# A change to a kernel

A Trainium2 kernel in raw Bass. Each change is traced through the code before it is run; then its result is given, and at the end why.

## The inputs

From the reference program:

~~~python
kernel_name = 'mk_conv_preact_d4_conv_nchw384_r2_eb9fee'
~~~

The reference program's inputs, by name, type and shape:

~~~text
x: float32 [2, 192, 64, 64]
L0_conv_w_qkv: float32 [576, 192]
L0_conv_w_dw3: float32 [576, 1, 3, 3]
L0_conv_w_dw5: float32 [576, 1, 5, 5]
L0_conv_w_dw7: float32 [576, 1, 7, 7]
L0_conv_w_pconv: float32 [576, 1728]
L0_conv_w_proj: float32 [192, 192]
L0_conv_temperature: float32 [8, 1, 1]
L0_conv_attn_scales: float32 [3]
L1_conv_w_qkv: float32 [576, 192]
L2_conv_W_proj: float32 [416, 192]
L2_conv_b_proj: float32 [416]
L2_conv_A_log: float32 [192, 16]
L2_conv_D: float32 [192]
L2_conv_dt_bias: float32 [192]
L2_conv_W_out: float32 [192, 192]
L2_conv_b_out: float32 [192]
L3_conv_w: float32 [192, 1, 7, 7]
L3_conv_b: float32 [192]
~~~

## The kernel

This version passes the check below. Parts that the changes do not touch are left out, as marked.

~~~python
import concourse.bass as bass
from concourse import mybir
from contextlib import ExitStack
F32 = mybir.dt.float32
BF16 = mybir.dt.bfloat16
F16 = mybir.dt.float16
ALU = mybir.AluOpType
ACT = mybir.ActivationFunctionType
AX = mybir.AxisListType.X
B, C, H, W = 2, 192, 64, 64
HW = H * W
HC = C // 2
QKV = 3 * C
HD = 24
HH = HC // HD
EPS_GN = 1e-5
BH = 2 * B
NT = 3
KS = [3, 5, 7]
PHASES = 32
BLOCKS = 128
TAPROWS = 56
YS = 3
MD = 3 * PHASES
# ... lines 25 to 28 left out
SHIFTED = [0, 1, 2, 5, 6, 7]
BP = 8
UPB = BP // 2
NBATCH = QKV // (2 * BP)
NK = 14
NBLK = B * PHASES
# ... lines 35 to 38 left out
class Arena:
    def __init__(self, mem, size):
        self.mem, self.size, self.at = mem, size, 0
    def take(self, *dims):
        n = 1
        for d in dims:
            n *= d
        v = self.mem[:, self.at:self.at + n]
        self.at += n
        assert self.at <= self.size, (self.at, self.size)
        if len(dims) == 2:
            v = v.rearrange("p (a b) -> p a b", a=dims[0])
        if len(dims) == 3:
            v = v.rearrange("p (a b c) -> p a b c", a=dims[0], b=dims[1])
        return v
    def take16(self, *dims, dt=BF16):
        n = 1
        for d in dims:
            n *= d
        v = self.mem[:, self.at:self.at + n // 2].bitcast(dt)
        self.at += n // 2
        assert self.at <= self.size
        if len(dims) == 2:
            v = v.rearrange("p (a b) -> p a b", a=dims[0])
        if len(dims) == 3:
            v = v.rearrange("p (a b c) -> p a b c", a=dims[0], b=dims[1])
        return v
# ... lines 66 to 69 left out
def linear(nc, out, wa, wc, o0, t, src, n0, n):
    last = None
    if t < 2:
        lo = 64 * t
        nc.tensor.matmul(out, wa[:, o0:o0 + 128], src[:, t, n0:n0 + n], start=True, stop=False)
        return nc.tensor.matmul(out, wc[lo:lo + 64, o0:o0 + 128], src[lo:lo + 64, 2, n0:n0 + n], start=False, stop=True)
    for b in range(B):
        lo = 64 * b
        nc.tensor.matmul(out[lo:lo + 64], wa[:, o0 + 128:o0 + 192], src[:, b, n0:n0 + n], start=True, stop=False)
    for b in range(B):
        lo = 64 * b
        last = nc.tensor.matmul(out[lo:lo + 64], wc[lo:lo + 64, o0 + 128:o0 + 192], src[lo:lo + 64, 2, n0:n0 + n],
                                start=False, stop=True)
    return last
def build(nc, inp, out):
    with ExitStack() as ctx:
        SIZE = 53100
        mem = ctx.enter_context(nc.sbuf_tensor("mem", [128, SIZE], F32))
        ps = ctx.enter_context(nc.psum_tensor("ps", [128, 8, 512], F32))
        n_sem = [0]
        def sem(name):
            n_sem[0] += 1
            return ctx.enter_context(nc.semaphore(f"{name}_{n_sem[0]}"))
# ... lines 93 to 99 stand in the diff
        sem.norm = ([sem("norm_x_loaded") for _ in range(NT)], sem("norm_consts"), sem("norm_moments"),
                    sem("norm_vector_chain"), sem("norm_averaged"), sem("norm_rooted"), sem("norm_var_ready"),
                    [sem("norm_tile_done") for _ in range(NT)])
        def dram(name, shape):
            return nc.dram_tensor(name, shape, F32).ap()
        base_d = nc.dram_tensor("base_phases", [QKV, TAPROWS, PITCH0], F16).ap()
        d_dram = nc.dram_tensor("depthwise_out", [PHASES, 3 * QKV, 4 * BLOCKS], F16).ap()
        planes_d = nc.dram_tensor("l3_planes", [B, C, TAPROWS, 2 * PLANE], F16).ap()
        conv_d = dram("l3_conv", [B, C, HW])
        x2 = dram("x_after_1", [B, C, HW])
        xin = inp["x"].rearrange("b c h w -> b c (h w)")
        xout = out.rearrange("b c h w -> b c (h w)")
        ar = Arena(mem, SIZE)
        ident = ar.take(128)
        gacc = ar.take(BH, 3 * HC)
        attn_w = ar.take(BH, HC)
        stats = ar.take(NT * 8, 6)
        keep = ar.at
        def fresh():
            a = Arena(mem, SIZE)
# ... lines 120 to 126 stand in the diff
        keep = ar.at
        layer0_attention(nc, sem, fresh(), ps, inp, vall, ident, gacc, attn_w, xin, xt, stats)
        x2_stored = layer1(nc, sem, fresh(), ps, inp, xt, x2, ident, gacc, attn_w, stats)
        layer2(nc, sem, fresh(), ps, inp, xt, x2, x2_stored, ident, stats)
        layer3(nc, sem, fresh(), ps, inp, xt, xout, planes_d, conv_d, stats)
def group_norm(nc, sem, ar, ps, inp, layer, ident, xt, x_dram=None, dst=None, phased=None, apply=True,
               more_sp=None, more_pool=None, ready_stats=None):
    gm = ar.take(2 * 192)
    stats = ar.take(NT * 8, 6)
    mv = ar.take(NT, 2)
    sq = ar.take(NT, 1)
    gst = ar.take(NT, 2)
    var = ar.take(NT)
    msq = ar.take(NT)
# ... lines 141 to 145 left out
    before = sem.norm_steps[0]
    steps = (NT * 8 if ready_stats is None else 0) + NT + 1 + 4 + 7
    sem.norm_steps[0] = before + steps
    stats = stats if ready_stats is None else ready_stats
    dst = xt if dst is None else dst
    L = layer
    def by_phase(t, r):
        return (phased[:, t, :].rearrange("p (f r y x) -> p f r y x", f=8, r=4, y=16)[:, :, r],
                xt[:, t, :].rearrange("p (y r x f) -> p f r y x", y=16, r=4, x=8)[:, :, r])
    with nc.Block() as block:
        @block.sync
        def _(sp):
            if x_dram is not None:
                for t in range(NT):
                    for p0, b, c0, n in pieces(t):
                        sp.dma_start(xt[p0:p0 + n, t, :], x_dram[b, c0:c0 + n, :]).then_inc(loaded[t], 16)
            if L == 0:
                sp.dma_start(ident, inp["ident"]).then_inc(consts, 16)
            sp.dma_start(gm, inp["gmat"]).then_inc(consts, 16)
            if more_sp is not None:
                more_sp(sp)
        if more_pool is not None:
            @block.gpsimd
            def _(pool):
                more_pool(pool)
        @block.vector
        def _(dve):
# ... lines 173 to 177 left out
            for t in range(NT):
                if x_dram is not None:
                    dve.wait_ge(loaded[t], 16 * len(pieces(t)))
                for k in range(8 if ready_stats is None else 0):
                    last = nc.vector.bn_stats(stats[:, t * 8 + k, :], xt[:, t, 512 * k:512 * k + 512])
                    last.then_inc(chain, 1)
# ... lines 184 to 192 left out
            nc.vector.tensor_tensor(mv[:, :, 1], mv[:, :, 1], sq[:, :, 0], ALU.add).then_inc(stat_done, 1)
# ... lines 194 to 207 left out
            if phased is not None:
                for t in range(2):
                    for r in range(4):
                        o, x = by_phase(t, r)
                        nc.vector.tensor_scalar(o, x, rs[:, t:t + 1], nb[:, t:t + 1], ALU.mult, ALU.add).then_inc(normed[t], 1)
            elif apply:
                nc.vector.tensor_scalar(dst[:, 0], xt[:, 0], rs[:, 0:1], nb[:, 0:1], ALU.mult, ALU.add).then_inc(normed[0], 1)
                nc.vector.tensor_scalar(dst[:, 1], xt[:, 1], rs[:, 1:2], nb[:, 1:2], ALU.mult, ALU.add).then_inc(normed[1], 1)
        @block.tensor
        def _(pe):
            pe.wait_ge(consts, 16 * (L + 2))
            pe.wait_ge(stat_done, L + 1)
            for t in range(NT):
                last = linear(nc, ps[:, t, 0:2], gm[:, 0:192], gm[:, 192:384], 0, t, mv, 0, 2)
            last.then_inc(averaged, 1)
        @block.scalar
        def _(act):
            act.wait_ge(ready, L + 1)
            nc.scalar.activation(sd, var, ACT.Sqrt).then_inc(rooted, 1)
            act.wait_ge(chain, before + steps)
            if phased is not None:
                for r in range(4):
                    o, x = by_phase(2, r)
                    nc.scalar.activation(o, x, ACT.Identity, bias=nb[:, 2:3], scale=rs[:, 2:3]).then_inc(normed[2], 1)
            elif apply:
                nc.scalar.activation(dst[:, 2], xt[:, 2], ACT.Identity, bias=nb[:, 2:3],
                                     scale=rs[:, 2:3]).then_inc(normed[2], 1)
    return rs, nb
def layer0_depthwise(nc, sem, ar, ps, inp, xin, ident, base_d, d_dram):
    xn = ar.take(NT, HW)
    at = ar.at
    raw = ar.take(NT, HW)
    group_norm(nc, sem, ar, ps, inp, 0, ident, raw, x_dram=xin, phased=xn)
    ar.at = at
    NM, NSTB, NWIN, NSTG = 5, 4, 3, 3
# ... lines 243 to 246 left out
    WB = BP * YS * MD
# ... lines 248 to 250 left out
    pw = xn.rearrange("p t n -> p (t n)")[:, 0:NK * QKV].bitcast(F16).rearrange("p (a k n) -> p a k n", a=2, k=NK)
# ... lines 252 to 294 left out
    def edge_taps(n, q):
        size, pitch = 8 * (q + 1), MD + PHASES - 8 * (q + 1)
        at = MD + 16 * (0, 1, 3)[q]
        src = w32[n % 2].rearrange("p (c s) -> p c s", s=TAPS0)[0:64 + TAPROWS, :, at:at + 2 * size]
# ... lines 299 to 308 left out
    with nc.Block() as block:
        @block.sync
        def _(sp):
# ... lines 312 to 331 left out
            def load_windows(n):
                slot, c0 = n % NWIN, 2 * BP * n
# ... lines 334 to 378 left out
        def _(pe):
            def base(m, g):
# ... lines 381 to 384 left out
                c0, x = 128 * m, slice(512 * g, 512 * g + 512)
# ... lines 386 to 390 left out
            def unit(n, k):
# ... lines 392 to 394 left out
                for pair in (2 * k, 2 * k + 1):
                    for o in (1, 0, 2):
                        lo, hi = 8 * (o == 0), BLOCKS - 8 * (o == 2)
                        for i, (a, xa) in enumerate(((0, 0), (1, 0), (0, 1))):
                            for t in range(2):
# ... lines 400 to 403 left out
                                c0 = a * WB + YS * MD * pair + MD * (0, 2, 1)[o]
# ... lines 405 to 420 left out
        def _(act):
            def base(m, g):
                j = 8 * m + g
                for b in range(B):
# ... lines 425 to 428 left out
                    nc.scalar.copy(stb_part(m, g, 0, b), base_psum(m, g, b).rearrange("p (r n) -> p r n", r=4)).then_inc(base_hi, 1)
            def taps(n):
# ... lines 431 to 435 left out
                src, dst = dense_taps(n)
                nc.scalar.copy(dst[0], src).then_inc(w_hi, 1)
                for q in range(3):
                    src, dst = edge_taps(n, q)
                    nc.scalar.copy(dst[0], src).then_inc(w_hi, 1)
            def unit(n, k):
# ... lines 442 to 445 left out
                nc.scalar.copy(stg_part(n, k, 0), dw_psum(u)).then_inc(dw_hi, 1)
# ... lines 447 to 449 left out
            for n in range(NBATCH):
# ... lines 451 to 456 left out
                if n in (PW_AT + 1, PW_AT + 4):
                    h = (n - PW_AT) // 3
                    act.wait_ge(pw_in, 16 * (h + 1))
                    nc.scalar.copy(pw[:, 0, NK // 2 * h:NK // 2 * (h + 1)], pw32).then_inc(pw_hi, 1)
        @block.gpsimd
        def _(pool):
            def shift(m, g):
                if g in SHIFTED:
# ... lines 465 to 467 left out
                    src, dst = grid(stb[0:width(m), (8 * m + g) % NSTB]), grid(ext[0:width(m), SHIFTED.index(g)])
                    if g >= 5:
                        src, dst = src[:, :, :, 0:7], dst[:, :, :, 1:8]
                    else:
                        src, dst = src[:, :, :, 1:8], dst[:, :, :, 0:7]
                    nc.gpsimd.tensor_copy(dst, src).then_inc(ext_done, 1)
            def split_taps(n):
                pool.wait_ge(w_hi, NTAP * (n + 1))
                src, dst = dense_taps(n)
                nc.gpsimd.tensor_tensor(dst[1], src, dst[0], ALU.subtract).then_inc(w_lo, 1)
                for q in range(3):
                    src, dst = edge_taps(n, q)
                    nc.gpsimd.tensor_tensor(dst[1], src, dst[0], ALU.subtract).then_inc(w_lo, 1)
# ... lines 481 to 491 left out
        def _(dve):
            def base(m, g):
                for b in range(B):
                    dve.wait_ge(base_hi, 2 * (8 * m + g) + b + 1)
                    nc.vector.tensor_tensor(stb_part(m, g, 1, b), base_psum(m, g, b).rearrange("p (r n) -> p r n", r=4),
                                            stb_part(m, g, 0, b), ALU.subtract).then_inc(base_lo, 1)
            def unit(n, k):
                u = UPB * n + k
                dve.wait_ge(dw_hi, u + 1)
                nc.vector.tensor_tensor(stg_part(n, k, 1), dw_psum(u), stg_part(n, k, 0), ALU.subtract).then_inc(dw_lo, 1)
# ... lines 502 to 508 left out
            for n in range(NBATCH):
                for k in range(UPB):
                    for m, g in base_before(n, k):
                        base(m, g)
                    unit(n, k)
                if n in (PW_AT + 2, PW_AT + 5):
                    h = (n - PW_AT) // 3
                    dve.wait_ge(pw_hi, h + 1)
                    half = slice(NK // 2 * h, NK // 2 * (h + 1))
                    nc.vector.tensor_tensor(pw[:, 1, half], pw32, pw[:, 0, half], ALU.subtract).then_inc(pw_lo, 1)
def layer0_pointwise(nc, sem, ar, ps, inp, d_dram, gacc, vall):
    NSLOT = 3
    pw = ar.take16(2, NK, QKV, dt=F16)
    dbuf = ar.take16(NSLOT, NK * 1024, dt=F16)
    dbuf = dbuf.rearrange("p s (k n) -> p s k n", k=NK)
    qkv = ar.take(2, 2 * C)
# ... lines 525 to 547 stand in the diff
                    for h in range(2):
# ... lines 549 to 588 stand in the diff
        def _(dve):
            nc.vector.memset(sqsum, 0.0).then_inc(cleared, 1)
            nc.vector.memset(ones, 1.0).then_inc(cleared, 1)
            dve.wait_ge(cleared, 2)
            for i in range(NBLK):
                dve.wait_ge(qkv_out, i + 1)
                if i >= 2:
                    dve.wait_ge(sq_added, i - 1)
# ... lines 597 to 633 stand in the diff
            sp.dma_start(wp[0:HC], inp["wproj0"]).then_inc(wp_loaded, 16)
# ... lines 635 to 704 stand in the diff
    ssq = ar.take(2, BH)
    nrm = ar.take(2, BH)
    rcp = ar.take(2, BH)
    dg = ar.take(BH, HC)
    sc = ar.take(BH, HC)
    bm = ar.take(HH)
    a = ar.take(BH, HD)
    e = ar.take(BH, HD)
    mx = ar.take(BH)
    ones = ar.take(HC)
    temp = ar.take(2)
    scl = ar.take(3)
    tri = ar.take(HD, HD)
    cmp = ar.take(BH * HD, HD)
    eq = ar.take(BH * HD, HD)
    rank = ar.take(BH, HD)
    em = ar.take(BH, HD)
    se = ar.take(BH)
    wsum = ar.take(BH, HD)
    ar.at = at
    (consts, chain, sums, roots, diag_k, bcast, centred, exped) = sem.attention
    P_ = slice(0, HC)
    def bc(v, shape):
        return v.to_broadcast(shape)
    with nc.Block() as block:
        @block.sync
        def _(sp):
            sp.dma_start(bm[P_], inp["head_mask"]).then_inc(consts, 16)
            sp.dma_start(temp[P_], inp["temperature_rows"]).then_inc(consts, 16)
            sp.dma_start(scl[P_], inp["scales_rows"]).then_inc(consts, 16)
            sp.dma_start(tri[P_], inp["tri"]).then_inc(consts, 16)
            if load is not None:
                for t in range(NT):
                    for p0, b, c0, n in pieces(t):
                        sp.dma_start(load[0][p0:p0 + n, t, :], load[1][b, c0:c0 + n, :]).then_inc(load[2], 16)
        @block.tensor
        def _(pe):
            pe.wait_ge(diag_k, layer + 1)
            nc.tensor.matmul(ps[P_, 0, 0:BH * HC], ones[P_, :], dg[P_].rearrange("p a c -> p (a c)"),
                             start=True, stop=True).then_inc(bcast, 1)
        @block.scalar
        def _(act):
            act.wait_ge(sums, layer + 1)
            nc.scalar.activation(nrm[P_], ssq[P_], ACT.Sqrt).then_inc(roots, 1)
            act.wait_ge(centred, layer + 1)
            nc.scalar.activation(e[P_], em[P_], ACT.Exp).then_inc(exped, 1)
        @block.vector
        def _(dve):
# ... lines 753 to 770 left out
            V.tensor_tensor(dg[P_], idb, bc(rcp[P_, 1, :].unsqueeze(2), [HC, BH, HC]), ALU.mult).then_inc(diag_k, 1)
# ... lines 772 to 780 left out
            else:
                step(V.tensor_scalar(a[P_], a[P_], 1.0 / float(HW) ** 0.5, None, ALU.mult))
            step(V.tensor_reduce(mx[P_], a[P_], AX, ALU.max))
            V.tensor_tensor(em[P_], a[P_], bc(mx[P_].unsqueeze(2), [HC, BH, HD]), ALU.subtract).then_inc(centred, 1)
            if layer == 0:
                for b in range(BH):
# ... lines 787 to 791 left out
                    step(V.tensor_tensor(eb, eb, tri[P_], ALU.mult))
                    step(V.tensor_tensor(cb, cb, eb, ALU.add))
                step(V.tensor_reduce(rank[P_], cmp[P_].rearrange("p (b i) j -> p b i j", b=BH), AX, ALU.add))
            dve.wait_ge(exped, layer + 1)
            parts = [HD // 2, HD * 2 // 3, HD * 3 // 4] if layer == 0 else [HD]
            for k, top in enumerate(parts):
                if layer == 0:
                    step(V.tensor_scalar(em[P_], rank[P_], float(top), None, ALU.is_lt))
                    step(V.tensor_tensor(em[P_], em[P_], e[P_], ALU.mult))
                else:
                    step(V.tensor_copy(em[P_], e[P_]))
                step(V.tensor_reduce(se[P_], em[P_], AX, ALU.add))
                step(V.reciprocal(se[P_], se[P_]))
                if layer == 0:
                    step(V.tensor_scalar(se[P_], se[P_], scl[P_, k:k + 1], None, ALU.mult))
                dst = wsum if k == 0 else em
                step(V.tensor_tensor(dst[P_], em[P_], bc(se[P_].unsqueeze(2), [HC, BH, HD]), ALU.mult))
                if k:
                    step(V.tensor_tensor(wsum[P_], wsum[P_], em[P_], ALU.add))
            for b in range(BH):
# ... lines 812 to 837 stand in the diff
            for h in range(4):
                s = slice(1024 * h, 1024 * h + 1024)
                if x_from is not None:
                    if h >= 2:
                        sp.wait_ge(added, q0 + 2 * NT * (h - 1))
# ... lines 843 to 895 stand in the diff
                        act.wait_ge(summed, q0 + NT * k + t + 1)
                        if k:
# ... lines 898 to 931 stand in the diff
    group_norm(nc, sem, ar, ps, inp, 1, ident, xt_, dst=xn, ready_stats=stats)
    ar.at = at
    SRC = [0, 2, 1]
    NB = HW // 128
    xt = ar.take(2, 2 * C)
    xx = ar.take(B * 2, C)
    wqk = ar.take(2, 2 * C)
    tt = ar.take(B * 2, 2 * C)
    wv = ar.take(2, C)
    wload = sem("l1_weights")
    tsum = sem("l1_transposed")
    tout = sem("l1_transposed_out")
    xxsum = sem("l1_xx_sum")
# ... lines 945 to 948 left out
    def parts(b):
# ... lines 950 to 952 left out
    with nc.Block() as block:
        @block.sync
        def _(sp):
            sp.dma_start(wqk[:, 0, :], inp["w1qk"][0:128, :]).then_inc(wload, 16)
            sp.dma_start(wqk[0:64, 1, :], inp["w1qk"][128:192, :]).then_inc(wload, 16)
            sp.dma_start(wv[0:HC], inp["w1v"]).then_inc(wload, 16)
# ... lines 959 to 1003 left out
        def _(act):
            for k in range(NB):
                act.wait_ge(tsum, k + 1)
                nc.scalar.copy(xt[:, k % 2, :], ps[:, k % 2, 0:2 * C]).then_inc(tout, 1)
# ... lines 1008 to 1020 left out
    ar.at = at + 2 * 2 * C + B * 2 * C + 2 * 2 * C + B * 2 * 2 * C + 2 * C
    attention(nc, sem, ar, ps, inp, ident, gacc, attn_w, 1)
    awt = ar.take(BH, HC)
    mm = ar.take(3 * C)
# ... lines 1025 to 1029 left out
    m_out = sem("l1_m_out")
    with nc.Block() as block:
        @block.tensor
        def _(pe):
            for bh in range(BH):
                ins = nc.tensor.transpose(ps[0:HC, 0, bh * HC:(bh + 1) * HC], attn_w[0:HC, bh, :], ident[0:HC, 0:HC])
            ins.then_inc(a_sum, 1)
            pe.wait_ge(a_out, 1)
            for b in range(B):
                for h in range(2):
                    nc.tensor.matmul(ps[:, 1 + b, h * HC:(h + 1) * HC], wv[0:HC, h, 0:128], awt[0:HC, 2 * b + h, :],
                                     start=(h == 0), stop=True, skip_group_check=True)
                    ins = nc.tensor.matmul(ps[64 * b:64 * b + 64, 3 + b, h * HC:(h + 1) * HC], wv[0:HC, h, 128:192],
                                           awt[0:HC, 2 * b + h, :], start=(h == 0), stop=True, skip_group_check=True)
            ins.then_inc(m_sum, 1)
        @block.scalar
        def _(act):
            act.wait_ge(a_sum, 1)
            nc.scalar.copy(awt[0:HC], ps[0:HC, 0, 0:BH * HC].rearrange("p (a c) -> p a c", a=BH)).then_inc(a_out, 1)
            act.wait_ge(m_sum, 1)
            nc.scalar.copy(ma, ps[:, 1:3, 0:C])
            for b in range(B):
                nc.scalar.copy(mc[64 * b:64 * b + 64], ps[64 * b:64 * b + 64, 3 + b, 0:C]).then_inc(m_out, 1)
    return product_block(nc, sem, ar, ps, "l1", xn, mm, (0, C), 2 * C, xt_, stats, x_to=x2)
def layer2(nc, sem, ar, ps, inp, xt, x2, x2_stored, ident, stats):
    xn = xt
    NPR = 2 * C + 64
# ... lines 1057 to 1066 left out
    at = ar.at
# ... lines 1068 to 1070 left out
    ar.at = at
    w16 = [ar.take16(2, NPR, dt=F16) for _ in range(2)]
    x16 = [ar.take16(2 * NT, 512, dt=F16).rearrange("p (s t) n -> p s t n", s=2) for _ in range(2)]
    assert ar.at <= ring_at
    ar.at = ring_at
    stage = ar.take(NT * N_STATE * 128)
    parts = stage.bitcast(BF16).rearrange("p (a n) -> p a n", a=3)
# ... lines 1078 to 1081 left out
    ar.at = at
# ... lines 1083 to 1087 left out
        for dst, src in ((wst[:, 0], inp["w2a"]), (wst[:, 1], inp["w2c"]), (woa, inp["wo2a"]), (woc, inp["wo2c"]),
                          (cols[:, 0:15], inp["cols2"]), (na, inp["alog2"]), (bias_s, inp["bcbias2"])):
# ... lines 1090 to 1094 left out
    norm_at.at = at
    group_norm(nc, sem, norm_at, ps, inp, 2, ident, xt, more_sp=load_weights, more_pool=convert_selector, ready_stats=stats)
# ... lines 1097 to 1102 left out
    x_hi = sem("l2_x_high_part")
    x_lo = sem("l2_x_low_part")
    summed = sem("l2_products_in_psum")
# ... lines 1106 to 1127 left out
    with nc.Block() as block:
        @block.sync
        def _(sp):
            for h in range(2):
                s = slice(2 * CH * h, 2 * CH * h + 2 * CH)
                sp.wait_ge(bcv, 5 * 4 * (h + 1))
                for part in range(3):
                    for b in range(B):
                        for x in range(2):
                            sp.dma_start(bc3[32 * part + 16 * b:32 * part + 16 * b + 16, x, s],
                                         parts[64 * b + 16 * x:64 * b + 16 * x + 16, part, s]).then_inc(moved, 16)
            sp.wait_ge(moved, 16 * 24)
        @block.tensor
        def _(pe):
# ... lines 1142 to 1149 left out
            PASSES = ((0, 0), (1, 0), (0, 1))
            pe.wait_ge(w_hi, 1)
            pe.wait_ge(w_lo, 1)
            for k in range(NK2):
                x = x16[k % 2]
                def bank(i):
# ... lines 1156 to 1191 left out
        def _(act):
            def high(k):
                if k >= 2:
                    act.wait_ge(summed, NOUT * (k - 1))
                nc.scalar.copy(x16[k % 2][:, 0], xn[:, :, 512 * k:512 * k + 512]).then_inc(x_hi, 1)
# ... lines 1197 to 1259 left out
    ar.at = ring_at
# ... lines 1261 to 1283 left out
    py = ps[:, 6:8, :]
# ... lines 1285 to 1402 left out
        def _(pool):
            for t in range(NT):
                for j in range(NCH):
                    if j % 2 == 0:
                        pool.wait_ge(dx_done, 2 * t + j // 2 + 1)
                    for n in range(N):
                        m = count(t, j, n)
                        if n + 2 in POOL_STATES:
                            pool.wait_ge(b_copied, pool_count(t, j, n + 2))
                            nc.gpsimd.tensor_tensor(dbx, dbx, dxs[t % 2][:, bass.ds(j * CH, CH)], ALU.mult).then_inc(dbx_pool, 1)
                        pool.wait_ge(carried, m + 3)
                        pool.wait_ge(c_copied, m + 2)
                        nc.gpsimd.tensor_tensor(hh[:, n % 4, :], hh[:, n % 4, :], cs[:, n % 2, :], ALU.mult).then_inc(hc_pool, 1)
# ... lines 1416 to 1471 left out
    ar.at = at
    bo = cols[:, 0:15].rearrange("p (t k) -> p t k", t=NT)[:, :, 4]
    product_block(nc, sem, ar, ps, "l2", y, wo, (0, 0), C, xt, stats, x_from=x2, x_wait=x2_stored, bias=bo)
def layer3(nc, sem, ar, ps, inp, xt, xout, planes_d, conv_d, stats):
# ... lines 1476 to 1483 left out
    at = ar.at
    win = ar.take16(NW, BP, PITCH, dt=F16)
    end = ar.at
    ar.at = at
    w32 = [ar.take(3 * WC) for _ in range(2)]
    ar.at = max(ar.at, end)
    stg = ar.take(2, 4 * 256)
    tmp = ar.take(HW)
    bias = ar.take(NT)
# ... lines 1493 to 1499 left out
    x_hi = sem("l3_high_part")
    x_lo = sem("l3_low_part")
    columns = sem("l3_mirrored_columns")
    shifted = sem("l3_shifted_planes")
    rows_done = sem("l3_mirrored_rows")
    stored = [sem("l3_planes_stored") for _ in range(NT)]
# ... lines 1506 to 1511 left out
    added = sem("l3_added")
# ... lines 1513 to 1519 left out
    def taps_of(n, q, o, t, a):
        c0 = (n * BP + q) * YS * M3 + o * M3
        return wh[64 * t:64 * t + TAPROWS, a, c0:c0 + M3]
    def bank(n):
        return 2 * (n % 4)
    with nc.Block() as block:
        @block.sync
        def _(sp):
# ... lines 1528 to 1542 left out
            for n in range(NB3):
# ... lines 1544 to 1547 left out
                for t in range(2):
                    for b in range(B):
                        c0 = CB * n + BP * t
# ... lines 1551 to 1616 left out
        def _(pool):
            def grid(v):
                return v.rearrange("p c r h (y x) -> p (c r h) y x", x=8)[:, :, 1:17]
            def taps(i):
                pool.wait_ge(tap_hi, i + 1)
                s = slice(3 * WC * i, 3 * WC * (i + 1))
                q = slice(0, 64 + TAPROWS)
                nc.gpsimd.tensor_tensor(wh[q, 1, s], w32[i % 2][q], wh[q, 0, s], ALU.subtract).then_inc(tap_lo, 1)
            for t in range(NT):
                pool.wait_ge(x_lo, 4 * (t + 1))
                pool.wait_ge(x_hi, 4 * (t + 1))
                k = t % 2
                nc.gpsimd.tensor_copy(grid(pl[:, k, 8:11])[:, :, :, 1:8], grid(pl[:, k, 5:8])[:, :, :, 0:7]).then_inc(shifted, 1)
                nc.gpsimd.tensor_copy(grid(pl[:, k, 11:14])[:, :, :, 0:7], grid(pl[:, k, 0:3])[:, :, :, 1:8]).then_inc(shifted, 1)
                taps(t)
            taps(3)
# ... lines 1633 to 1695 left out
    rows = [(0, p, r) for p in range(8) for r in range(4)]
# ... lines 1697 to 1756 left out
~~~

## The check

Each version is built for the chip and then run in the instruction-level simulator with its race detector on. The run must end, and the outputs must be finite and agree with the reference within bounds. A version can fail by a data race, a semaphore race, a deadlock, NaN or inf, wrong values, a read of memory that it has not written, or a refusal by the build. The simulator fills memory that was never written with NaN and refuses most reads of bytes that still belong to an earlier tile. The race detector takes semaphore waits and drains, with what follows from them, as order. Queue order serves between TensorE's matmuls and transposes, except in the row-tile case below; on another engine it does not order a compute instruction's write after an earlier compute instruction's read, whatever the distance. It also counts as data races, when nothing orders them, two engines on one PSUM bank and 32-partition quadrant, reads included; two matmuls from different row tiles of one tiling mode into one bank and quadrant; and two Pool instructions in which different Q7 cores both read or both write the same 16 partitions, the cores being counted from each operand's start partition. A wait on an engine's compute instruction covers its earlier compute instructions. Most reads of SBUF or PSUM bytes last written under another tensor's name are refused, padding included.

## Change 1, to the kernel above

~~~diff
--- before.py
+++ after.py
@@ -93,7 +93,7 @@
         sem.norm_steps = [0]
         sem.product = [sem(n) for n in ("product_weights_high_part", "product_weights_low_part", "product_x_high_part",
                                         "product_x_low_part", "product_in_psum", "product_added")]
-        sem.product_uses = [0]
+        sem.product_uses = [0, 0]
         sem.attention = [sem(n) for n in ("attn_consts", "attn_chain", "attn_square_sums", "attn_roots", "attn_k_diagonal",
                                           "attn_k_broadcast", "attn_centred", "attn_exp")]
         sem.attention_steps = [0]
@@ -120,7 +120,7 @@
             a.at = keep
             return a
         layer0_depthwise(nc, sem, fresh(), ps, inp, xin, ident, base_d, d_dram)
-        vall = mem[:, SIZE - NBLK * C:SIZE].rearrange("p (k c) -> p k c", c=C)
+        vall = mem[:, SIZE - NT * HW:SIZE].bitcast(F16).rearrange("p (a t n) -> p a t n", a=2, t=NT)
         layer0_pointwise(nc, sem, fresh(), ps, inp, d_dram, gacc, vall)
         ar = fresh()
         xt = ar.take(NT, HW)
@@ -525,23 +525,27 @@
     sq = ar.take(2, 2 * C)
     sqsum = ar.take(B, 2 * C)
     ones = ar.take(1)
-    assert ar.at <= ar.size - NBLK * C
+    assert ar.at <= ar.size - NT * HW
     NJ = PHASES // 2
-    HALF = QKV // 2
     d_loaded = [[sem("l0_depthwise_loaded") for _ in range(2)] for _ in range(NSLOT)]
     acc_done = sem("l0_pconv_done")
+    v_sum = sem("l0_v_in_psum")
+    v_hi = sem("l0_v_high_part")
+    v_lo = sem("l0_v_low_part")
     qkv_out = sem("l0_qkv_in_sbuf")
     gram_sum = sem("l0_gram_in_psum")
     cleared = sem("l0_square_sums_cleared")
     squared = sem("l0_squares")
     sq_added = sem("l0_squares_added")
     norm_sum = sem("l0_square_sums_in_psum")
+    v_tiles = ps[:, 4, :].rearrange("p (b f n) -> p b f n", b=B, f=2)
+    v_rest = ps[:, 5, 0:256].rearrange("p (f n) -> p f n", f=2)
     with nc.Block() as block:
         @block.sync
         def _(sp):
             for j in range(NJ):
                 if j >= NSLOT:
-                    sp.wait_ge(acc_done, 4 * (j - NSLOT + 1))
+                    sp.wait_ge(v_sum, j - NSLOT + 1)
                 for f in range(2):
                     src, dst = d_dram[2 * j + f], dbuf[:, j % NSLOT, :, 512 * f:512 * f + 512]
                     sp.dma_start(dst[:, 0:NK - 1], src[0:128 * (NK - 1)].rearrange("(k p) n -> p k n", p=128)).then_inc(d_loaded[j % NSLOT][f], 16)
@@ -549,40 +553,72 @@
                         sp.dma_start(dst[64 * h:64 * h + 64, NK - 1], src[128 * (NK - 1):3 * QKV]).then_inc(d_loaded[j % NSLOT][f], 16)
         @block.tensor
         def _(pe):
+            PASSES = ((0, 0), (0, 1), (1, 0))
+            def qk_psum(i):
+                return ps[:, i % 4, 0:2 * C]
+            def pixels(i, a, k, rows):
+                j, f, b = i // 4, i // 2 % 2, i % 2
+                c0 = 512 * f + 256 * a + 128 * b
+                return dbuf[rows, j % NSLOT, k, c0:c0 + 128]
+            def vconv(j):
+                if j:
+                    pe.wait_ge(v_lo, j)
+                last = NK - 1
+                for k in range(NK):
+                    d = dbuf[:, j % NSLOT, k].rearrange("p (f a b n) -> p a b f n", f=2, a=2, b=B)
+                    for n, (a, wa) in enumerate(PASSES):
+                        first, final = k == 0 and n == 0, k == last and n == 2
+                        for b in range(B):
+                            rows = slice(64 * b, 64 * b + 64) if k == last else slice(0, 128)
+                            nc.tensor.matmul(v_tiles[:, b], pw[rows, wa, k, 2 * C:2 * C + 128], d[rows, a, b],
+                                             start=(first and b == 0), stop=final, skip_group_check=True)
+                        for b in range(B):
+                            rows = slice(64 * b, 64 * b + 64) if k == last else slice(0, 128)
+                            ins = nc.tensor.matmul(v_rest[64 * b:64 * b + 64], pw[rows, wa, k, 2 * C + 128:3 * C], d[rows, a, b],
+                                                   start=first, stop=final, skip_group_check=True)
+                ins.then_inc(v_sum, 1)
             def pconv(i):
-                j, f, b = i // 4, i // 2 % 2, i % 2
-                if i >= 2:
-                    pe.wait_ge(qkv_out, i - 1)
-                for k in range(NK):
-                    for n, (a, wa) in enumerate(((0, 0), (0, 1), (1, 0))):
-                        for h in range(2):
-                            rows = slice(64 * h, 64 * h + 64) if k == NK - 1 else slice(0, 128)
-                            d = dbuf[rows, j % NSLOT, k, 512 * f + 256 * a + 128 * b:512 * f + 256 * a + 128 * b + 128]
-                            ins = nc.tensor.matmul(ps[:, 2 * (i % 2) + h, 0:HALF], d, pw[rows, wa, k, HALF * h:HALF * h + HALF],
-                                                   start=(k == 0 and n == 0), stop=(k == NK - 1 and n == 2))
-                ins.then_inc(acc_done, 1)
+                if i >= 4:
+                    pe.wait_ge(qkv_out, i - 3)
+                for k in range(NK - 1):
+                    for n, (a, wa) in enumerate(PASSES):
+                        nc.tensor.matmul(qk_psum(i), pixels(i, a, k, slice(0, 128)), pw[:, wa, k, 0:2 * C], start=(k == 0 and n == 0), stop=False)
+            def pconv_last(i):
+                k = NK - 1
+                for n, (a, wa) in enumerate(PASSES):
+                    for m in range(2):
+                        rows = slice(64 * m, 64 * m + 64)
+                        ins = nc.tensor.matmul(qk_psum(i + m), pixels(i + m, a, k, rows), pw[rows, wa, k, 0:2 * C], start=False, stop=(n == 2))
+                        if n == 2:
+                            ins.then_inc(acc_done, 1)
             def gram(i):
                 b, f = i % 2, i // 2
                 x = qkv[:, i % 2, :]
                 pe.wait_ge(qkv_out, i + 1)
                 for h in range(2):
-                    ins = nc.tensor.matmul(ps[0:HC, 4 + b, HC * h:HC * h + HC], x[:, h * HC:(h + 1) * HC], x[:, C + h * HC:C + (h + 1) * HC],
-                                           start=(f == 0 and h == 0), stop=(f == PHASES - 1), skip_group_check=True)
+                    c0 = C * b + HC * h
+                    ins = nc.tensor.matmul(ps[0:HC, 6, c0:c0 + HC], x[:, h * HC:(h + 1) * HC], x[:, C + h * HC:C + (h + 1) * HC],
+                                           start=(i == 0 and h == 0), stop=(f == PHASES - 1), skip_group_check=True)
                 ins.then_inc(gram_sum, 1)
-            for i in range(NBLK):
-                if i % 2 == 0:
-                    j = i // 4
-                    pe.wait_ge(d_loaded[j % NSLOT][i // 2 % 2], 48 * (j // NSLOT + 1))
+            for i in range(0, NBLK, 2):
+                j = i // 4
+                pe.wait_ge(d_loaded[j % NSLOT][i // 2 % 2], 48 * (j // NSLOT + 1))
                 pconv(i)
+                pconv(i + 1)
+                pconv_last(i)
                 if i:
+                    gram(i - 2)
                     gram(i - 1)
+                if i % 4 == 2:
+                    vconv(j)
+            gram(NBLK - 2)
             gram(NBLK - 1)
             pe.wait_ge(sq_added, NBLK)
             for b in range(B):
                 for x in range(2):
                     for h in range(2):
                         c0 = C * x + HC * h
-                        ins = nc.tensor.matmul(ps[0:HC, 6, 4 * x + 2 * b + h:4 * x + 2 * b + h + 1], sqsum[:, b, c0:c0 + HC], ones,
+                        ins = nc.tensor.matmul(ps[0:HC, 7, 4 * x + 2 * b + h:4 * x + 2 * b + h + 1], sqsum[:, b, c0:c0 + HC], ones,
                                                start=(b == 0 and x == 0 and h == 0), stop=True, skip_group_check=True)
             ins.then_inc(norm_sum, 1)
         @block.vector
@@ -597,37 +633,39 @@
                 nc.vector.tensor_tensor(sq[:, i % 2], qkv[:, i % 2], qkv[:, i % 2], ALU.mult).then_inc(squared, 1)
                 dve.wait_ge(squared, i + 1)
                 nc.vector.tensor_tensor(sqsum[:, i % 2], sqsum[:, i % 2], sq[:, i % 2], ALU.add).then_inc(sq_added, 1)
+                if i % 4 == 3:
+                    j = i // 4
+                    s = slice(256 * j, 256 * j + 256)
+                    dve.wait_ge(v_hi, j + 1)
+                    nc.vector.tensor_tensor(vall[:, 1, 0:2, s], v_tiles.rearrange("p b f n -> p b (f n)"), vall[:, 0, 0:2, s], ALU.subtract)
+                    nc.vector.tensor_tensor(vall[:, 1, 2, s], v_rest.rearrange("p f n -> p (f n)"), vall[:, 0, 2, s], ALU.subtract).then_inc(v_lo, 1)
         @block.scalar
         def _(act):
+            def v_high(j):
+                act.wait_ge(v_sum, j + 1)
+                s = slice(256 * j, 256 * j + 256)
+                nc.scalar.copy(vall[:, 0, 0:2, s], v_tiles.rearrange("p b f n -> p b (f n)"))
+                nc.scalar.copy(vall[:, 0, 2, s], v_rest.rearrange("p f n -> p (f n)")).then_inc(v_hi, 1)
             for i in range(NBLK):
                 act.wait_ge(acc_done, i + 1)
                 if i >= 2:
                     act.wait_ge(gram_sum, i - 1)
                     act.wait_ge(squared, i - 1)
-                bank = 2 * (i % 2)
-                nc.scalar.copy(qkv[:, i % 2, 0:HALF], ps[:, bank, 0:HALF])
-                nc.scalar.copy(qkv[:, i % 2, HALF:2 * C], ps[:, bank + 1, 0:2 * C - HALF])
-                nc.scalar.copy(vall[:, PHASES * (i % 2) + i // 2, :], ps[:, bank + 1, 2 * C - HALF:HALF]).then_inc(qkv_out, 1)
+                nc.scalar.copy(qkv[:, i % 2], ps[:, i % 4, 0:2 * C]).then_inc(qkv_out, 1)
+                if i % 4 == 3:
+                    v_high(i // 4)
             act.wait_ge(gram_sum, NBLK)
             nc.scalar.copy(gacc[0:HC, :, HC:2 * HC].rearrange("p (b h) c -> p b h c", b=B),
-                           ps[0:HC, 4:6, 0:2 * HC].rearrange("p b (h c) -> p b h c", h=2))
+                           ps[0:HC, 6, 0:2 * C].rearrange("p (b h c) -> p b h c", b=B, h=2))
             act.wait_ge(norm_sum, 1)
-            nc.scalar.copy(gacc[0:HC, 0, 0:2 * BH], ps[0:HC, 6, 0:2 * BH])
+            nc.scalar.copy(gacc[0:HC, 0, 0:2 * BH], ps[0:HC, 7, 0:2 * BH])
 def layer0_attention(nc, sem, ar, ps, inp, vall, ident, gacc, attn_w, xin, xt, stats):
     x_loaded = sem("l0_x_loaded")
     attention(nc, sem, ar, ps, inp, ident, gacc, attn_w, 0, (xt, xin, x_loaded))
-    m0 = ar.take(BH, C)
     wp = ar.take(2, C)
-    vs = ar.take(4, 512)
-    assert ar.at <= ar.size - NBLK * C
+    mm = ar.take(3 * C)
     wp_loaded = sem("l0_wproj_loaded")
     m_sum = sem("l0_m_in_psum")
-    m_out = sem("l0_m_in_sbuf")
-    v_sum = sem("l0_v_transposed")
-    v_out = sem("l0_v_in_sbuf")
-    o_sum = sem("l0_out_in_psum")
-    o_add = sem("l0_out_added")
-    NG = B * 8
     with nc.Block() as block:
         @block.sync
         def _(sp):
@@ -635,70 +673,21 @@
         @block.tensor
         def _(pe):
             pe.wait_ge(wp_loaded, 16)
-            for bh in range(BH):
-                ins = nc.tensor.matmul(ps[0:HC, bh, 0:C], attn_w[0:HC, bh, :], wp[0:HC, bh % 2, :], start=True, stop=True)
+            for b in range(B):
+                second = attn_w[0:HC, 2 * b + 1]
+                nc.tensor.matmul(ps[0:HC, b, 0:C], attn_w[0:HC, 2 * b, :], wp[0:HC, 0, :], start=True, stop=True)
+                nc.tensor.matmul(ps[HC:128, b, 0:C], second[:, 0:128 - HC], wp[0:HC, 1, :], start=True, stop=True)
+                ins = nc.tensor.matmul(ps[64 * b:64 * b + 64, 2, 0:C], second[:, 128 - HC:HC], wp[0:HC, 1, :], start=True, stop=True)
             ins.then_inc(m_sum, 1)
-            pe.wait_ge(m_out, 1)
-            for i in range(NG + 1):
-                if i < NG:
-                    b, r, q = i // 8, i // 2 % 4, i % 2
-                    if i >= 2:
-                        pe.wait_ge(v_out, i - 1)
-                    for h in range(2):
-                        for f in range(4):
-                            ins = nc.tensor.transpose(ps[0:HC, 2 * (i % 2) + h, 128 * f:128 * f + 128],
-                                                      vall[:, PHASES * b + 8 * r + 4 * q + f, HC * h:HC * h + HC], ident)
-                    ins.then_inc(v_sum, 1)
-                if i >= 1:
-                    k = i - 1
-                    b, bank = k // 8, 4 + 2 * (k % 2)
-                    pe.wait_ge(v_out, k + 1)
-                    if k >= 2:
-                        pe.wait_ge(o_add, 2 * (k - 1))
-                    for out, c0, n in ((ps[:, bank, :], 0, 128), (ps[64 * b:64 * b + 64, bank + 1, :], 128, 64)):
-                        for h in range(2):
-                            ins = nc.tensor.matmul(out, m0[0:HC, 2 * b + h, c0:c0 + n], vs[0:HC, 2 * (k % 2) + h, :],
-                                                   start=(h == 0), stop=(h == 1))
-                    ins.then_inc(o_sum, 1)
         @block.scalar
         def _(act):
             act.wait_ge(m_sum, 1)
-            nc.scalar.copy(m0[0:HC], ps[0:HC, 0:BH, 0:C]).then_inc(m_out, 1)
-            for i in range(NG):
-                act.wait_ge(v_sum, i + 1)
-                if i >= 2:
-                    act.wait_ge(o_sum, i - 1)
-                for h in range(2):
-                    k = 2 * (i % 2) + h
-                    ins = nc.scalar.copy(vs[0:HC, k, :].rearrange("p (n f) -> p f n", f=4),
-                                         ps[0:HC, k, :].rearrange("p (f n) -> p f n", f=4))
-                ins.then_inc(v_out, 1)
-        @block.vector
-        def _(dve):
-            def part_of(v, i):
-                r, q = i // 2 % 4, i % 2
-                return v.rearrange("p (y r x f) -> p y r x f", y=16, r=4, x=8)[:, :, r, :, 4 * q:4 * q + 4]
-            def moments(i):
-                b, k = i // 8, i % 8
-                lo = 64 * b
-                dve.wait_ge(o_add, 2 * (i + 1))
-                nc.vector.bn_stats(stats[:, 8 * b + k, :], part_of(xt[:, b, :], i))
-                nc.vector.bn_stats(stats[lo:lo + 64, 16 + k, :], part_of(xt[lo:lo + 64, 2, :], i))
-            dve.wait_ge(x_loaded, 16 * 4)
-            for i in range(NG):
-                b, r, q, bank = i // 8, i // 2 % 4, i % 2, 4 + 2 * (i % 2)
-                lo = 64 * b
-                def part(v):
-                    return part_of(v, i)
-                def summed(v):
-                    return v.rearrange("p (y x f) -> p y x f", y=16, x=8)
-                dve.wait_ge(o_sum, i + 1)
-                nc.vector.tensor_tensor(part(xt[:, b, :]), summed(ps[:, bank, :]), part(xt[:, b, :]), ALU.add).then_inc(o_add, 1)
-                nc.vector.tensor_tensor(part(xt[lo:lo + 64, 2, :]), summed(ps[lo:lo + 64, bank + 1, :]),
-                                        part(xt[lo:lo + 64, 2, :]), ALU.add).then_inc(o_add, 1)
-                if i:
-                    moments(i - 1)
-            moments(NG - 1)
+            nc.scalar.copy(mm.rearrange("p (b c) -> p b c", b=3), ps[:, 0:3, 0:C])
+    def block_of(t, k):
+        return xt[:, t, :].rearrange("p (y r x f) -> p y r x f", y=16, r=4, x=8)[:, :, k // 2, :, 4 * (k % 2):4 * (k % 2) + 4]
+    product_block(nc, sem, ar, ps, "l0", None, mm, (0, C), 2 * C, xt, stats, x_wait=(x_loaded, 64),
+                  parts=(vall[:, 0], vall[:, 1]), scale=1.0, block_of=block_of)
+    assert ar.at <= ar.size - NT * HW
 def attention(nc, sem, ar, ps, inp, ident, gacc, attn_w, layer, load=None):
     at = ar.at
     tmp = ar.take(BH, HC)
@@ -812,26 +801,33 @@
                 step(V.tensor_tensor(attn_w[P_, b, :].rearrange("p (h j) -> p h j", h=HH),
                                      bc(wsum[P_, b, :].unsqueeze(1), [HC, HH, HD]),
                                      bc(bm[P_].unsqueeze(2), [HC, HH, HD]), ALU.mult))
-def product_block(nc, sem, ar, ps, tag, src, w, ia, ic, xt, stats, x_from=None, x_to=None, x_wait=None, bias=None):
-    SCALE = 64.0
+def product_block(nc, sem, ar, ps, tag, src, w, ia, ic, xt, stats, x_from=None, x_to=None, x_wait=None, bias=None,
+                  parts=None, scale=64.0, block_of=None):
+    SCALE = scale
     NK = HW // 512
     w16 = [ar.take16(w.free_size(), dt=F16) for _ in range(2)]
-    x16 = [ar.take16(2 * NT, 512, dt=F16).rearrange("p (s t) n -> p s t n", s=2) for _ in range(2)]
+    if parts is None:
+        x16 = [ar.take16(2 * NT, 512, dt=F16).rearrange("p (s t) n -> p s t n", s=2) for _ in range(2)]
     if x_from is not None:
         xr = ar.take(2 * NT, 1024).rearrange("p (s t) n -> p s t n", s=2)
         biased = ar.take(NT, 512)
     (w_hi, w_lo, x_hi, x_lo, summed, added) = sem.product
-    use = sem.product_uses[0]
+    use, splits = sem.product_uses
     sem.product_uses[0] = use + 1
-    k0, q0 = NK * use, NT * NK * use
+    sem.product_uses[1] = splits + (parts is None)
+    k0, q0 = NK * splits, NT * NK * use
     if x_from is not None:
         bias_in = sem(f"{tag}_bias_added")
         loaded = [sem(f"{tag}_residual_loaded") for _ in range(2)]
-    else:
+    elif x_to is not None:
         stored = sem(f"{tag}_stored")
+    def operand(xa, t, k):
+        return x16[k % 2][:, xa, t] if parts is None else parts[xa][:, t, 512 * k:512 * k + 512]
+    def block(t, k):
+        return xt[:, t, 512 * k:512 * k + 512] if block_of is None else block_of(t, k)
     out_free, out0 = (added, q0) if x_from is None else (bias_in, 0)
-    with nc.Block() as block:
-        @block.sync
+    with nc.Block() as program:
+        @program.sync
         def _(sp):
             if x_from is not None:
                 sp.wait_ge(x_wait[0], x_wait[1])
@@ -843,53 +839,55 @@
                     for t in range(NT):
                         for p0, b, c0, n in pieces(t):
                             sp.dma_start(xr[p0:p0 + n, h % 2, t], x_from[b, c0:c0 + n, s]).then_inc(loaded[h % 2], 16)
-                else:
+                elif x_to is not None:
                     sp.wait_ge(added, q0 + 2 * NT * (h + 1))
                     for t in range(NT):
                         for p0, b, c0, n in pieces(t):
                             sp.dma_start(x_to[b, c0:c0 + n, s], xt[p0:p0 + n, t, s]).then_inc(stored, 16)
-        @block.tensor
+        @program.tensor
         def _(pe):
             PASSES = ((0, 0), (1, 0), (0, 1))
             pe.wait_ge(w_hi, use + 1)
             pe.wait_ge(w_lo, use + 1)
             for k in range(NK):
-                x = x16[k % 2]
                 def bank(t):
                     q = NT * k + t
                     if q >= 8:
                         pe.wait_ge(out_free, out0 + q - 7)
                     return ps[:, q % 8, :]
-                pe.wait_ge(x_hi, k0 + k + 1)
-                pe.wait_ge(x_lo, k0 + k + 1)
+                if parts is None:
+                    pe.wait_ge(x_hi, k0 + k + 1)
+                    pe.wait_ge(x_lo, k0 + k + 1)
                 out = [bank(0), bank(1)]
                 for t in range(2):
                     for n, (a, xa) in enumerate(PASSES):
-                        nc.tensor.matmul(out[t], w16[a][:, ia[t]:ia[t] + 128], x[:, xa, t], start=(n == 0), stop=False)
+                        nc.tensor.matmul(out[t], w16[a][:, ia[t]:ia[t] + 128], operand(xa, t, k), start=(n == 0), stop=False)
                 for n, (a, xa) in enumerate(PASSES):
                     for t in range(2):
                         p = slice(64 * t, 64 * t + 64)
-                        ins = nc.tensor.matmul(out[t], w16[a][p, ic:ic + 128], x[p, xa, 2], start=False, stop=(n == 2))
+                        ins = nc.tensor.matmul(out[t], w16[a][p, ic:ic + 128], operand(xa, 2, k)[p], start=False, stop=(n == 2))
                         if n == 2:
                             ins.then_inc(summed, 1)
                 out = bank(2)
                 for n, (a, xa) in enumerate(PASSES):
                     for b in range(B):
-                        nc.tensor.matmul(out[64 * b:64 * b + 64], w16[a][:, ia[b] + 128:ia[b] + C], x[:, xa, b], start=(n == 0), stop=False)
+                        nc.tensor.matmul(out[64 * b:64 * b + 64], w16[a][:, ia[b] + 128:ia[b] + C], operand(xa, b, k), start=(n == 0), stop=False)
                 for n, (a, xa) in enumerate(PASSES):
                     for b in range(B):
                         p = slice(64 * b, 64 * b + 64)
-                        ins = nc.tensor.matmul(out[p], w16[a][p, ic + 128:ic + C], x[p, xa, 2], start=False, stop=(n == 2))
+                        ins = nc.tensor.matmul(out[p], w16[a][p, ic + 128:ic + C], operand(xa, 2, k)[p], start=False, stop=(n == 2))
                 ins.then_inc(summed, 1)
-        @block.scalar
+        @program.scalar
         def _(act):
             def high(k):
                 if k >= 2:
                     act.wait_ge(summed, q0 + NT * (k - 1))
                 nc.scalar.copy(x16[k % 2][:, 0], src[:, :, 512 * k:512 * k + 512]).then_inc(x_hi, 1)
-            high(0)
+            if parts is None:
+                high(0)
             nc.scalar.activation(w16[0], w, ACT.Copy, scale=SCALE).then_inc(w_hi, 1)
-            high(1)
+            if parts is None:
+                high(1)
             for k in range(NK):
                 if x_from is not None:
                     for t in range(NT):
@@ -898,34 +896,39 @@
                             act.wait_ge(added, q0 + NT * (k - 1) + t + 1)
                         nc.scalar.activation(biased[:, t], ps[:, (NT * k + t) % 8, :], ACT.Identity, bias=bias[:, t:t + 1], scale=1.0 / SCALE
                                              ).then_inc(bias_in, 1)
-                if k + 2 < NK:
+                if parts is None and k + 2 < NK:
                     high(k + 2)
-        @block.gpsimd
+        @program.gpsimd
         def _(pool):
-            for k in range(NK):
+            for k in range(NK if parts is None else 0):
                 pool.wait_ge(x_hi, k0 + k + 1)
                 nc.gpsimd.tensor_tensor(x16[k % 2][:, 1], src[:, :, 512 * k:512 * k + 512], x16[k % 2][:, 0], ALU.subtract).then_inc(x_lo, 1)
-        @block.vector
+        @program.vector
         def _(dve):
             V = nc.vector
             dve.wait_ge(w_hi, use + 1)
             V.scalar_tensor_tensor(out=w16[1], in0=w, scalar=SCALE, in1=w16[0], op0=ALU.mult, op1=ALU.subtract).then_inc(w_lo, 1)
+            if x_from is None and x_wait is not None:
+                dve.wait_ge(*x_wait)
             for k in range(NK):
-                s, h = slice(512 * k, 512 * k + 512), k // 2
+                h = k // 2
                 for t in range(NT):
-                    o = xt[:, t, s]
+                    o = block(t, k)
                     if x_from is None:
                         dve.wait_ge(summed, q0 + NT * k + t + 1)
-                        V.scalar_tensor_tensor(out=o, in0=ps[:, (NT * k + t) % 8, :], scalar=1.0 / SCALE, in1=o, op0=ALU.mult, op1=ALU.add
-                                               ).then_inc(added, 1)
+                        p = ps[:, (NT * k + t) % 8, :]
+                        if block_of is None:
+                            V.scalar_tensor_tensor(out=o, in0=p, scalar=1.0 / SCALE, in1=o, op0=ALU.mult, op1=ALU.add).then_inc(added, 1)
+                        else:
+                            V.tensor_tensor(o, p.rearrange("p (f y x) -> p y x f", y=16, x=8), o, ALU.add).then_inc(added, 1)
                     else:
                         dve.wait_ge(bias_in, NT * k + t + 1)
                         dve.wait_ge(loaded[h % 2], 64 * (h // 2 + 1))
                         V.tensor_tensor(o, biased[:, t], xr[:, h % 2, t, 512 * (k % 2):512 * (k % 2) + 512], ALU.add).then_inc(added, 1)
                 for t in range(NT):
                     dve.wait_ge(added, q0 + NT * k + t + 1)
-                    V.bn_stats(stats[:, 8 * t + k, :], xt[:, t, s])
-    return (stored, 16 * 16) if x_from is None else None
+                    V.bn_stats(stats[:, 8 * t + k, :], block(t, k))
+    return (stored, 16 * 16) if x_to is not None else None
 def layer1(nc, sem, ar, ps, inp, xt_, x2, ident, gacc, attn_w, stats):
     xn = ar.take(NT, HW)
     at = ar.at
~~~

### Trace

1. The hunks in diff order:
   - `product_uses` becomes `[0, 0]`.
   - `vall` becomes an F16 view `[p, 2, 3, 4096]` over the last `NT * HW` words of `mem`.
   - `layer0_pointwise` gets `v_sum`, `v_hi`, `v_lo`, with `v_tiles` in bank 4 and `v_rest` in bank 5. The q/k products use banks 0 to 3, the gram bank 6 and the norms bank 7.
   - The loader waits on `v_sum` instead of `acc_done`.
   - PE is rewritten as `pconv`, `pconv_last`, `vconv` and `gram`, while DVE and ACT gain the v split.
   - `layer0_attention` drops the transposes and its own output loop, builds `mm` in banks 0 to 2 and calls `product_block`.
   - `product_block` gains `parts`, `scale` and `block_of`, and renames the block to `program`.

2. Space. `vall` holds 2·3·4096 halves, which is 12288 words, equal to `NT * HW`. The pointwise arena is 8064 (pw) + 21504 (dbuf) + 768 + 768 + 768 + 1 = 31873 words above a keep of 128 + 1152 + 384 + 144 = 1808, so 33681. The limit is 53100 − 12288 = 40812. It fits with room to spare.

3. Loader reuse. Does `sp.wait_ge(v_sum, j - NSLOT + 1)` cover the q/k reads of the same slot? For j = 3 it waits for `v_sum` 1, from the last matmul of `vconv(0)`. That call comes at i = 2, after `pconv(0..3)` and `pconv_last(0)`, `pconv_last(2)`. The Trainium skill's TensorE page states that matmuls start and end in program order, so the wait covers them all.

4. Could the rewritten queues deadlock?
   - At i = 4, `pconv(4)` waits `qkv_out` 1 and `pconv(5)` waits 2. Those are blocks 0 and 1, which ACT copies with no gram wait.
   - ACT block 2 needs `gram_sum` 1, from `gram(0)` at i = 2. There `gram(0)` waits `qkv_out` 1, and `gram(1)` waits 2; both are met by `acc_done` 2 from i = 0.
   - `vconv(0)` has no wait. `vconv(1)`, at i = 6, waits `v_lo` 1. DVE gives this after block 3, whose `qkv_out` 4 needs `acc_done` 4 and `gram_sum` 2, both issued by i = 2. `v_hi` 1 needs `v_sum` 1.
   - At the end, `gram(62)` and `gram(63)` wait `qkv_out` 63 and 64. Block 63 needs `gram_sum` 62, from `gram(61)` at i = 62. ACT meets `v_high(14)` after block 59, and `vconv(14)` ran at i = 58.

   The chain advances.

5. q/k banks. `ps[:, i % 4, 0:2 * C]` is 384 columns of a 512-column bank. `pconv(i)` waits `qkv_out` i − 3, meaning block i − 4 has been copied out of the same bank. ACT is thus ordered against PE.
   In `pconv_last`, the 64-row products alternate with m = 0 on rows 0..63 into bank i % 4 and m = 1 on rows 64..127 into bank (i + 1) % 4. The row tiles go to different banks. This place is clean.

6. Gram and norms. `start=(i == 0 and h == 0)` clears bank 6 for partitions 0..95 once. The groups sit at columns 192b + 96h, up to 384, and are disjoint, so the first write of each finds clear bits and overwrites. ACT reads after `gram_sum` 64. Bank 7 is read after `norm_sum` 1. Nothing wrong there.

7. Flags in `vconv`. `v_tiles = ps[:, 4, :].rearrange("p (b f n) -> p b f n", ...)`, so b = 0 is columns 0..255 of bank 4 and b = 1 is columns 256..511 of the same bank. `start=(first and b == 0)` clears the bank once and b = 1 then overwrites. The accumulation flags are right.

8. Row tiles in `vconv`. Which array rows feed bank 4 when k = 13? `rows = slice(64 * b, 64 * b + 64) if k == last`. For n = 0, b = 0 the operands are `pw[0:64, 0, 13, 384:512]` and `d[0:64, 0, 0]`, the row tile at 0, with output `v_tiles[:, 0]`: bank 4, partitions 0..127. The next instruction, b = 1, uses `pw[64:128, ...]` and `d[64:128, 0, 1]`, the row tile at 64, with output `v_tiles[:, 1]`: again bank 4, partitions 0..127.
   Both have 64 contraction rows and 128 output partitions, hence one tiling mode, and share a bank and all four quadrants. They differ only in columns.

9. Does any line order the pair? Between the two `nc.tensor.matmul` calls there is no wait, drain or other instruction; the only semaphore is on the last `ins`. The Trainium skill's PSUM page says that different row tiles cannot access one bank at the same time, that software must synchronise them, and that such a pair into one bank × quadrant raises the collision. The check excludes row tiles from PE queue order. The suspicion stands, for three passes in each of 16 values of j.

10. Is `v_rest` alike? Its outputs are `v_rest[64 * b:64 * b + 64]`: b = 0 writes partitions 0..63 and b = 1 writes 64..127 of bank 5. Different quadrants, so no conflict arises there.

11. Split of v. ACT copies banks 4 and 5 after `v_sum` j + 1, DVE subtracts after `v_hi` j + 1, and PE returns after `v_lo` j. The three engines never overlap on those banks, and each increment on the second instruction covers the first.

12. `layer0_attention`. The first two products fill partitions 0..95 and 96..127 of bank b, and the third fills 64b..64b + 63 of bank 2, all with rows 0..95. So `mm` reads `ps[:, 0:3, 0:C]` fully written, behind `m_sum`. Slice `512 * k` of `vall` holds phases 4k..4k + 3, matching `block_of` with r = k // 2 and q = k % 2.

13. `product_block`. `k0 = NK * splits` skips the layer 0 use, which makes no `x_hi`/`x_lo`; `q0 = 24 * use` matches 24 increments per use of `summed` and `added`. Its 64-row products go to `out[0]` and `out[1]`, separate banks, or to separate halves of `bank(2)`. The residual waits for `x_loaded` 64 = 16 · 4 pieces. These closings are sound.

14. Weighing. One fault was found: in `vconv` at k = 13, matmuls from row tiles 0 and 64 go back to back into bank 4 on the same quadrants. It is in the instruction stream on every schedule, first at j = 0, and nothing orders it. Values would otherwise agree, and no deadlock or space fault competes. The forecast is a data race reported on bank 4.

Verdict before the run: it fails with a data race (chance of passing: 5 in 100).

### Result

The version failed with a data race.

~~~text
PsumBankConflict: PSUM bank conflict (core 0): PE WRITE(ps) and the earlier PE WRITE(ps) both use PSUM bank 4, partitions 0-31, and nothing orders them: the earlier instruction is PE instruction #5681 and engine PE is only synchronized with PE instructions through #5436. PSUM collision: two Tensor Engine matmuls from different row tiles (stationary operands at SBUF partitions 0 and 64, tiling mode 64x128) write the same PSUM bank quadrant (partitions 0-127 and 0-127) without ordering. The PE array runs different row tiles of one tiling mode concurrently; on trn2 this is NRT error 1004 (PSUM_COLLISION) at 4 or more fp32 columns per matmul and silently wrong sums at 1-2 columns.
Prior Instruction I-8354 :  PE Matmult out=[dt.float32@ps_set+2048:[[4096, 128], [1, 256]]] in=[dt.float16@mem_set+33056:[[106200, 64], [512, 2], [1, 128]], dt.float16@mem_set+11488:[[106200, 64], [1, 128]]] start_tensor_calc=False stop_tensor_calc=False tile_size=(64, 128) tile_position=(0, 0) 
Current Instruction I-8355 :  PE Matmult out=[dt.float32@ps_set+2304:[[4096, 128], [1, 256]]] in=[dt.float16@mem_set+6829984:[[106200, 64], [512, 2], [1, 128]], dt.float16@mem_set+6808288:[[106200, 64], [1, 128]]] start_tensor_calc=False stop_tensor_calc=False tile_size=(64, 128) tile_position=(64, 0) 
~~~

## Trying a fix

Step 8 found this fault. The message's I-8354 and I-8355 are `vconv` products at k = 13: stationary operands at partitions 0 and 64, tiling 64x128, outputs `ps_set+2048` and `ps_set+2304`, the two halves of bank 4. Each row tile needs its own bank.

~~~diff
--- before.py
+++ after.py
@@ -539,6 +539,6 @@
     sq_added = sem("l0_squares_added")
     norm_sum = sem("l0_square_sums_in_psum")
-    v_tiles = ps[:, 4, :].rearrange("p (b f n) -> p b f n", b=B, f=2)
-    v_rest = ps[:, 5, 0:256].rearrange("p (f n) -> p f n", f=2)
+    v_tiles = ps[:, 4:6, 0:256].rearrange("p b (f n) -> p b f n", f=2)
+    v_rest = ps[:, 7, 0:256].rearrange("p (f n) -> p f n", f=2)
     with nc.Block() as block:
         @block.sync
@@ -572,5 +572,5 @@
                             rows = slice(64 * b, 64 * b + 64) if k == last else slice(0, 128)
                             nc.tensor.matmul(v_tiles[:, b], pw[rows, wa, k, 2 * C:2 * C + 128], d[rows, a, b],
-                                             start=(first and b == 0), stop=final, skip_group_check=True)
+                                             start=first, stop=final, skip_group_check=True)
                         for b in range(B):
                             rows = slice(64 * b, 64 * b + 64) if k == last else slice(0, 128)
@@ -615,4 +615,5 @@
             gram(NBLK - 1)
             pe.wait_ge(sq_added, NBLK)
+            pe.wait_ge(v_lo, NJ)
             for b in range(B):
                 for x in range(2):
~~~

`v_tiles` now puts b = 0 in bank 4 and b = 1 in bank 5, each with its own start. `v_rest` moves to bank 7 and keeps its disjoint quadrants. The norms share bank 7, so PE first waits for `v_lo` 16, which follows ACT's and DVE's last reads. `vconv(15)` and `gram(63)` are issued before that wait, so it cannot deadlock. SBUF totals stay the same. A hidden fault in the rewritten attention or product code is the main remaining risk. Chance of passing: 88 in 100.

The patched version passed the check.

The run confirms that separate banks for the two row tiles of `v_tiles` remove the reported pair and that no other fault shows; the patched version was not run on a chip. It cures the fault. Bank 7 now holds `v_rest` as well as the norm products, and the norm products no longer overlap with the last v split. "Each row tile needs its own bank" is one cure, not the only one: `v_rest` keeps both row tiles in one bank, in different quadrants, and a wait between the two would also order them. The `v_lo` wait was not tested alone. The other row-tile pairs, in `v_rest`, `pconv_last` and `product_block`, need no mending.

## Why change 1 failed

The deciding rule is in the check and the Trainium skill's PSUM page: different row tiles of one tiling mode may not write one bank and quadrant at once, and queue order does not order them. The old `pconv` also alternated these row halves, but put them in banks `2 * (i % 2) + h`. A chip would be affected: the page reports error 1004 from 4 fp32 columns per matmul, and these have 256.

The trace in hindsight. The forecast was right. Steps 8 and 9 decided it. Recounted: 33681 against 40812 words, 16 values of j, `gram_sum` 62 before block 63, 24 increments per use. The first run settles the doubt of step 9 on ordering but stops at j = 0. The patched version runs to the end and passes, which bears out for it the closings of steps 4, 11, 12 and 13 on deadlock, the split, the attention and `product_block`. The count of 4 pieces in step 13 rests on `pieces`, left out, but the removed line `dve.wait_ge(x_loaded, 16 * 4)` bears it out.

To carry over. When matmuls share a PSUM bank, check the contraction rows of every one of them, a short last chunk included: where two come from different row tiles of one tiling mode and share a quadrant, disjoint columns do not help. Give each row tile its own bank or its own quadrants, or order the two with a semaphore.
